# A change to a kernel

A Trainium2 kernel in raw Bass. Each change is traced through the code before it is run; then its result is given, and at the end why.

## The inputs

From the reference program:

~~~python
kernel_name = 'mk_decoder_preln_d2_seqx_r8_7fb845'
~~~

The reference program's inputs, by name, type and shape:

~~~text
x: float32 [64, 64, 256]
ctx_2048: float32 [64, 64, 256]
L0_attn_mu_r: float32 [256]
L0_attn_mu_k: float32 [256]
L0_attn_mu_v: float32 [256]
L0_attn_wkv_w: float32 [256]
L0_attn_wkv_u: float32 [256]
L0_attn_Wr: float32 [256, 256]
L0_attn_Wk: float32 [256, 256]
L0_attn_Wv: float32 [256, 256]
L0_attn_Wo: float32 [256, 256]
L0_xattn_w_in: float32 [192, 64]
L0_xattn_b_in: float32 [192]
L0_xattn_w_out: float32 [64, 64]
L0_xattn_b_out: float32 [64]
L0_xattn_w_ct: float32 [64, 64]
L0_xattn_b_ct: float32 [64]
L0_ffn_w_gate_up: float32 [2048, 256]
L0_ffn_w_proj: float32 [256, 1024]
L1_attn_Wq: float32 [256, 256]
L1_attn_bq: float32 [256]
L1_attn_Wk: float32 [256, 256]
L1_attn_bk: float32 [256]
L1_attn_Wv: float32 [256, 256]
L1_attn_bv: float32 [256]
L1_attn_Wo: float32 [256, 256]
L1_attn_bo: float32 [256]
L1_ffn_Wr: float32 [256, 8]
L1_ffn_Wg: float32 [8, 256, 256]
L1_ffn_Wu: float32 [8, 256, 256]
L1_ffn_Wd: float32 [8, 256, 256]
~~~

## The kernel

This version passes the check below. Parts that the changes do not touch are left out, as marked.

~~~python
from contextlib import ExitStack
import numpy as np
import concourse.bass as bass
from concourse import mybir
F32 = mybir.dt.float32
BF16 = mybir.dt.bfloat16
ALU = mybir.AluOpType
ACT = mybir.ActivationFunctionType
AX = mybir.AxisListType
P = 128
SEQS, T, D = 64, 64, 256
PAIRS = SEQS * T // P
NT = D // P
S2 = P // T
HW = 8
HD = T // HW
NH = 16
# ... lines 18 to 21 left out
GROUP = 64
E8 = 8
PARTS_R = 2
REGION = SEQS * T // PARTS_R
BLOCKS = 2 * REGION // P + E8 - 1
EPS_LN = 1e-5
EPS_F32 = float(np.finfo(np.float32).eps)
# ... lines 29 to 34 left out
C_EPS = C_LOWER + E8 * E8
C_MHALF = C_EPS + 1
C_ONE = C_MHALF + 1
C_BEFORE = C_ONE + 1
C_ONES = C_BEFORE + P
C_UPTO = C_ONES + P
C_STARTS = C_UPTO + 64
# ... lines 42 to 48 stand in the diff
    c[:, C_ID:C_ID + P] = np.eye(P)
    for h in range(8):
        c[row // DH == h, C_H16 + h] = DH ** -0.5
    for mt in range(NT):
        i = mt * P + row[:, None]
        j = mt * BAND + np.arange(WIN)[None, :]
        c[:, C_BAND + mt * WIN:C_BAND + (mt + 1) * WIN] = np.where(abs(i - j) <= BAND, 0.0, -BIG)
    c[:, C_CAUSAL:C_CAUSAL + T] = np.where(np.arange(T)[None, :] <= row[:, None] % T, 0.0, -BIG)
    i, j = np.divmod(np.arange(E8 * E8), E8)
    c[:, C_LOWER:C_LOWER + E8 * E8] = (j < i).astype(np.float32)[None, :]
    c[:, C_EPS] = EPS_LN
    c[:, C_MHALF] = -0.5
    c[:, C_ONE] = 1.0
    c[:, C_BEFORE:C_BEFORE + P] = np.triu(np.ones((P, P)), 1)
    c[:, C_ONES:C_ONES + P] = 1.0
# ... lines 64 to 71 stand in the diff
def wait(eng, sem, value):
    if isinstance(value, int) and value <= 0:
        return
    eng.wait_ge(sem, value)
def over(eng, n, step):
    step(0, 0, True, False)
# ... lines 78 to 83 left out
def by_parity(i, u, each=16):
    return ((i - u) * (each // 2)) + each if not isinstance(i, int) else (i // 2 + 1) * each
def broadcast_row(dram, offset, n):
    return bass.AP(dram.tensor, offset, [[0, P], [1, n]])
def by_tile(to, vector):
    return [(to[:, t:t + 1], vector[t * P:(t + 1) * P].rearrange("(p a) -> p a", a=1)) for t in range(NT)]
class Core:
    def __init__(self, nc, ctx):
# ... lines 92 to 95 left out
        self.c = self.sb("const_sb", [P, C_ALL])
        self.ps = ctx.enter_context(nc.psum_tensor("ps", [P, 8, 512], F32))
# ... lines 98 to 100 left out
    def sb(self, name, shape, dt=F32, ctx=None):
        return (ctx or self.ctx).enter_context(self.nc.sbuf_tensor(name, shape, dt))
    def sem(self, name):
        self.sems.append(self.nc.alloc_semaphore(name=name))
        return self.sems[-1]
# ... lines 106 to 110 left out
def normalise(nc, v, core, out, p, width=1):
    last = None
    for w in range(width):
        last = nc.vector.tensor_scalar(out[:, w, :] if width > 1 else out,
                                       core.x[:, p + w, :], core.stat[:, p + w, 0:1],
                                       core.stat[:, p + w, 1:2], ALU.subtract, ALU.mult)
    return last
class Finish:
    def __init__(self, core, name, ctx):
        self.core = core
# ... lines 121 to 124 left out
        self.made = core.sem(f"{name}_made")
        self.rstd = core.sem(f"{name}_rstd")
    def statistics(self, nc, v, p, u):
        v.wait_ge(self.made, nth(p, 3, 1))
        nc.vector.bn_stats(self.bst[:], self.xnew[u][:]).then_inc(self.made, 1)
        v.wait_ge(self.made, nth(p, 3, 2))
        nc.vector.tensor_scalar(self.core.x[:, p, :], self.xnew[u][:], 1.0, None, ALU.mult)
        nc.vector.bn_aggr(self.agg[:], self.bst[:]).then_inc(self.made, 1)
    def reciprocal_std(self, nc, g, p):
        g.wait_ge(self.made, nth(p, 3, 3))
# ... lines 135 to 141 left out
def begin_loads(core, name, loads):
    landed = core.nc.alloc_semaphore(name=name)
    with core.nc.Block() as block:
        @block.sync
        def _(sp):
            for to, of in loads:
                sp.dma_start(to, of).then_inc(landed, 16)
    return landed, 16 * len(loads)
def load_x(core, x_dram, const_dram, first, others, zeros, tiles):
    nc = core.nc
    parts, each = 4, PAIRS // 4
    with ExitStack() as ctx:
        bst = core.sb("load_bst", [P, PAIRS, 6], ctx=ctx)
        var = core.sb("load_var", [P, PAIRS], ctx=ctx)
        landed = [core.sem(f"load_x{i}") for i in range(parts)]
        consts, cleared = core.sem("load_constants"), core.sem("load_cleared")
# ... lines 158 to 160 left out
        rows = x_dram.rearrange("(n s) t d -> (s t) n d", s=S2)
# ... lines 162 to 164 left out
        with nc.Block() as block:
            @block.sync
            def _(sp):
                sp.dma_start(core.c[:], const_dram).then_inc(consts, 16)
                for to, of in first:
                    sp.dma_start(to, of).then_inc(weights[0], 16)
# ... lines 171 to 180 left out
            def _(a):
                for i in range(parts):
                    a.dma_start(core.x[:, i * each:(i + 1) * each, :],
                                rows[:, i * each:(i + 1) * each, :]).then_inc(landed[i], 16)
                for i in range(1, len(tiles), 2):
                    a.wait_ge(turned, i + 1)
                    to, of = copy_tile(i)
                    nc.scalar.activation(to, of, ACT.Copy).then_inc(copied[1], 1)
            @block.vector
            def _(v):
                for z in zeros:
                    nc.vector.memset(z, 0.0).then_inc(cleared, 1)
                for p in range(PAIRS):
                    if p % each == 0:
                        v.wait_ge(landed[p // each], 16)
# ... lines 196 to 203 left out
            def _(g):
                g.wait_ge(cleared, len(zeros))
                for to, of in others:
                    g.dma_start(to, of).then_inc(weights[1], 16)
# ... lines 208 to 214 left out
def wide_attention(core, name, ctx_dram, w=None):
    nc, c, ps = core.nc, core.c, core.ps
    banded = w is not None
    NHS = S2 * HW
# ... lines 219 to 226 left out
    ROWS = 6
    PARTS = 3
    R_MAX = 96
    MX = HW * NT
    with ExitStack() as ctx:
        def sb(n, shape, dt=F32):
            return core.sb(f"{name}_{n}", shape, dt, ctx=ctx)
        def sem(n):
            return core.sem(f"{name}_{n}")
        def per_buffer(n):
            return [[sem(f"{n}{u}{s}") for s in range(S2)] for u in range(2)]
# ... lines 238 to 240 left out
        parts = sb("parts", [P, 2, PARTS, D], BF16)
        rest = sb("rest", [P, 2, D])
        scratch = [core.nc.dram_tensor(f"{name}_rows{u}", (2, P, ROWS, D), BF16).ap() for u in range(2)]
        qp = [[sb(f"qp{u}{s}", [P, HW, D], BF16) for s in range(S2)] for u in range(2)]
        kp = [[sb(f"kp{u}{s}", [P, HW, D], BF16) for s in range(S2)] for u in range(2)]
# ... lines 246 to 255 left out
        on = sb("on", [P, D])
# ... lines 257 to 280 left out
        with nc.Block() as block:
            @block.sync
            def _(sp):
                def load_context(p, u):
                    if banded:
                        wait(sp, gated, 2 * (p - 1))
                        to = enc[u][:]
                    else:
                        wait(sp, v_made, p - 1)
                        to = qk[u][:, 1, :]
                    sp.dma_start(to, ctx_dram.rearrange("(n s) t d -> n (s t) d", s=S2)[p]).then_inc(landed[u], 16)
                def store(p, u):
                    sp.wait_ge(left_over, 2 * (p + 1))
                    at = 0
                    for part, n in Q_ROWS:
                        src = parts[:, 0, part, :].rearrange("p (a d) -> p a d", a=1).broadcast_to([P, n, D])
                        sp.dma_start(scratch[u][0, :, at:at + n, :], src).then_inc(stored[u], 16)
                        at += n
                    at = 0
                    for n in K_ROWS:
                        sp.dma_start(scratch[u][1, :, at:at + n, :], parts[:, 1, 0:n, :]).then_inc(stored[u], 16)
                        at += n
                def place(p, u, s):
                    if s == 0:
                        sp.wait_ge(stored[u], by_parity(p, u, 96))
                    else:
                        wait(sp, scores_t, idx(p - 2, HW * (s + 1)))
                    for m, to in enumerate((qp, kp)):
                        for a in range(QUADS // 2):
                            src = scratch[u][m].rearrange("(g h d) r x -> h (d r) g x", g=QUAD, h=QUADS)[s * QUADS // 2 + a]
                            sp.dma_start(to[u][s][0:ROWS * HD, a * QUAD:(a + 1) * QUAD, :], src).then_inc(placed[u][s], 16)
                def place_maxima(p, u, s):
                    sp.wait_ge(max_kept, run(p, s) + 1)
                    for part in range(PARTS):
                        row = qp[u][s][R_MAX + part:R_MAX + part + 1, :, :].rearrange("a h (m n) -> a (h m) n", n=P)
                        sp.dma_start(row, mrow[s][part * MX:(part + 1) * MX, :]).then_inc(rows_in[u][s], 16)
# ... lines 317 to 332 left out
                sp.wait_ge(preset, 1)
# ... lines 334 to 708 left out
def gated_mlp(core, name, chunks, gate_w, up_w, down_w, router=None, out_dram=None, landed=None):
    nc, c, ps = core.nc, core.c, core.ps
    moe = router is not None
    C = chunks
    BANK_G, BANK_D, BANK_X, BANK_L = 0, 2, 4, 5
    TURN, EVAC, ROUTE = (2, 3, 4) if moe else (0, 0, 2)
    with ExitStack() as ctx:
        def sb(n, shape, dt=F32):
            return core.sb(f"{name}_{n}", shape, dt, ctx=ctx)
        def sem(n):
            return core.sem(f"{name}_{n}")
# ... lines 720 to 726 left out
        if moe:
# ... lines 728 to 734 left out
            logits, routed, route_exp, added = sem("logits"), sem("routed"), sem("route_exp"), sem("added")
            left = [sem(f"out_left{u}") for u in range(2)]
            ROUTED = 12
        else:
            parts = [sb(f"parts{u}", [P, 3, NT, P], BF16) for u in range(2)]
# ... lines 740 to 744 left out
            squared, summed, ms_made, inv_made = sem("squared"), sem("summed"), sem("ms"), sem("inv")
# ... lines 746 to 749 left out
        with nc.Block() as block:
            @block.tensor
            def _(pe):
# ... lines 753 to 758 left out
                def gate_up(p, u, j):
# ... lines 760 to 763 left out
                    rows = [xt[u][:, kt, :] for kt in range(NT)] if moe else [parts[u][:, n, kt, :] for n in range(3) for kt in range(NT)]
# ... lines 765 to 820 left out
            def _(a):
                def keep_x(p, u):
# ... lines 823 to 826 left out
                    to = xt[u if moe else 0]
# ... lines 828 to 857 left out
            def _(v):
# ... lines 859 to 868 left out
                def first_rest(p, u):
                    v.wait_ge(x_ready, p + 1)
                    wait(v, left_over, 2 * p)
                    nc.vector.tensor_tensor(rest[:], xt[0][:], parts[u][:, 0, :, :], ALU.subtract).then_inc(left_over, 1)
                def last_part(p, u):
                    v.wait_ge(rounded, p + 1)
                    nc.vector.tensor_tensor(parts[u][:, 2, :, :], rest[:], parts[u][:, 1, :, :], ALU.subtract).then_inc(left_over, 1)
                def add_expert(p, u, j):
                    v.wait_ge(downed, idx(p, j) + 1)
                    if j == 0:
                        v.wait_ge(routed, nth(p, ROUTED, ROUTED))
                        wait(v, left[u], by_parity(p - 2, u) if not isinstance(p, int) or p >= 2 else 0)
                        old = core.x[:, p, :]
                    else:
                        v.wait_ge(added, idx(p, j))
                        old = acc[u][:]
                    nc.vector.scalar_tensor_tensor(out=acc[u][:], in0=ps[:, BANK_D + j % 2, 0:D], scalar=wt[u][:, j:j + 1],
                                                   in1=old, op0=ALU.mult, op1=ALU.add).then_inc(added, 1)
# ... lines 887 to 911 left out
                def mean_square(p):
                    v.wait_ge(summed, p + 1)
                    nc.vector.tensor_scalar(ms[:], ps[:, BANK_L, 0:1], 1.0 / FF, 4 * EPS_F32, ALU.mult, ALU.add).then_inc(ms_made, 1)
                def new_x(p, u):
                    v.wait_ge(inv_made, p + 1)
                    v.wait_ge(downed, idx(p, C))
                    nc.vector.scalar_tensor_tensor(out=fin.xnew[u][:], in0=ps[:, BANK_D + u, 0:D], scalar=inv[:],
                                                   in1=core.x[:, p, :], op0=ALU.mult, op1=ALU.add).then_inc(fin.made, 1)
# ... lines 920 to 964 left out
            if moe:
                @block.sync
                def _(sp):
                    def step(p, u, first, last):
                        sp.wait_ge(added, idx(p, C))
                        sp.dma_start(out_dram.rearrange("(n s) t d -> n (s t) d", s=S2)[p], acc[u][:]).then_inc(left[u], 16)
                    over(sp, PAIRS, step)
                    for u in range(2):
                        sp.wait_ge(left[u], 16 * (PAIRS // 2))
            else:
                @block.gpsimd
                def _(g):
                    def step(p, u, first, last):
                        for j in range(C):
# ... lines 979 to 982 left out
                            if j == 0:
                                wait(g, summed, p)
# ... lines 985 to 995 left out
WIDE = 1024
TERNARY_SETS = 2 * FF // P * D // WIDE + NT * FF // WIDE
def load_ternary(core, ctx, w_gu, w_proj):
    nat = core.sb("tern_rows", [P, TERNARY_SETS, WIDE], ctx=ctx)
    loads, gu_sets = [], TERNARY_SETS - NT
    for i in range(TERNARY_SETS):
        if i < gu_sets:
            rows = WIDE // D
            src = w_gu.rearrange("(r p) d -> p r d", p=P)[:, i * rows:(i + 1) * rows, :]
# ... lines 1005 to 1008 left out
def ternary_weights(core, ctx, nat, landed):
    nc, ps = core.nc, core.ps
# ... lines 1011 to 1015 left out
    with ExitStack() as stage:
        sb = lambda n, shape, dt=F32: core.sb(f"tern_{n}", shape, dt, ctx=stage)
        half = sb("half", [P, sets, wide], BF16)
        quant = sb("quant", [P, sets, wide], BF16)
        total, thr, nthr = (sb(n, [P, wide // GROUP]) for n in ("total", "thr", "nthr"))
        scale = sb("scale", [P, wide // GROUP], BF16)
        up, dn, q = (sb(n, [P, wide], BF16) for n in ("up", "dn", "q"))
# ... lines 1023 to 1025 left out
        halved, steps, added, turned, copied, id_made = (
            core.sem(f"tern_{n}") for n in ("halved", "steps", "added", "turned", "copied", "ident"))
        tiles = []
        for r in range(gu_rows):
            for kt in range(NT):
                at = r * D + kt * P
                tiles.append((gu_t[:, kt, r * P:(r + 1) * P], at // wide, at % wide))
# ... lines 1033 to 1038 left out
        with nc.Block() as block:
            @block.vector
            def _(v):
                nc.vector.tensor_copy(ident[:], core.ident).then_inc(id_made, 1)
                for i in range(sets):
                    done = lambda k: v.wait_ge(steps, nth(i, PER, k))
                    v.wait_ge(halved, i + 1)
                    nc.vector.tensor_reduce(total[:], groups(half[:, i, :]), AX.X, ALU.add, apply_absolute_value=True).then_inc(steps, 1)
                    done(1)
                    nc.vector.tensor_scalar(scale[:], total[:], 1.0 / GROUP, floor, ALU.mult, ALU.max).then_inc(steps, 1)
# ... lines 1049 to 1057 left out
                    wait(v, added, 2 * (i - 1))
                    nc.vector.tensor_tensor(groups(wh[i % 2][:]), groups(q[:]), spread(scale[:]), ALU.mult).then_inc(steps, 1)
            @block.gpsimd
            def _(g):
                for i in range(sets):
                    g.wait_ge(steps, nth(i, PER, PER))
                    wait(g, added, 2 * i)
                    nc.gpsimd.tensor_tensor(diff[:], wh[i % 2][:], half[:, i, :], ALU.subtract).then_inc(added, 1)
                    g.wait_ge(added, 2 * i + 1)
                    nc.gpsimd.tensor_tensor(quant[:, i, :], half[:, i, :], diff[:], ALU.add).then_inc(added, 1)
            @block.tensor
            def _(pe):
                pe.wait_ge(id_made, 1)
                for n, (_, i, at) in enumerate(tiles):
                    pe.wait_ge(added, 2 * (i + 1))
                    wait(pe, copied, n - 7)
                    nc.tensor.transpose(ps[:, n % 8, 0:P // 2].bitcast(BF16), quant[:, i, at:at + P], ident[:]).then_inc(turned, 1)
# ... lines 1075 to 1090 left out
            loads.append((gu[:, t, :, m * D:(m + 1) * D], of[:, t * P:(t + 1) * P, :].rearrange("e k f -> k e f")))
        loads.append((down[:, t, :, :], wd[:, t * P:(t + 1) * P, :].rearrange("e k f -> k e f")))
    return (router, gu, down), loads
ROWS = BLOCKS * P
ROW = D + 2
CLEAR = 13
# ... lines 1097 to 1103 stand in the diff
        @block.gpsimd
        def _(g):
            nc.gpsimd.memset(zero[:].rearrange("p a d -> p (a d)"), 0.0).then_inc(made, 1)
            g.wait_ge(made, 1)
            nc.gpsimd.tensor_copy(zero[:, :, D:D + 1], core.c[:, C_SPARE:C_SPARE + CLEAR].rearrange("p (a b) -> p a b", b=1)).then_inc(made, 1)
        @block.sync
        def _(sp):
            sp.wait_ge(made, 2)
            for h in range(PARTS_R):
# ... lines 1113 to 1131 stand in the diff
    TURNED = {i + 1: [PP + i] for i in range(PP)}
    LOGITS = {i + 2: [PP + i] for i in range(PP)}
    FULL = {(k + 1) * G + 1: PER + k for k in range(PER)}
    EXPS = {n + 1: g for n, g in FULL.items()}
    RANKS = {n + 2: g for n, g in FULL.items()}
    PLACES = {n + 3: g for n, g in FULL.items()}
# ... lines 1138 to 1143 stand in the diff
        def sem(n):
            return core.sem(f"{name}_{n}")
        row = [sb(f"row{k}", [P, PAIRS, ROW]) for k in range(2)]
        xt = [sb(f"xt{u}", [P, NT, P]) for u in range(2)]
        z, ex, prob, rank, chosen, wts, t1, t2 = (
            sb(n, [P, G, E8]) for n in ("z", "ex", "prob", "rank", "chosen", "wts", "t1", "t2"))
        sel, first, second = (sb(n, [P, GROUPS, G, E8]) for n in ("sel", "first", "second"))
        s1, s2 = (sb(n, [P, PP, E8]) for n in ("s1", "s2"))
        start = [sb(f"start{k}", [P, PP]) for k in range(2)]
# ... lines 1153 to 1155 left out
        at = [sb(f"at{k}", [P, PAIRS], I32) for k in range(2)]
        tokens, over_start, n_blocks, upto, ends = (
            sb("tokens", [P, E8]), sb("over_start", [P, E8, REGION // P]), sb("n_blocks", [P, E8]),
            sb("upto", [P, E8, E8]), sb("ends", [P, E8]))
        begin = sb("begin", [P, E8])
        past, expert_f, expert_c = sb("past", [P, BLOCKS, E8]), sb("expert_f", [P, BLOCKS]), sb("expert_c", [P, BLOCKS])
        expert = [sb(f"expert{h}", [P, BLOCKS], I32) for h in range(PARTS_R)]
        xb = [sb(f"xb{r}", [P, ROW]) for r in range(RB)]
        to = [sb(f"to{r}", [P, 1], I32) for r in range(RB)]
        xbt = [sb(f"xbt{u}", [P, NT, P]) for u in range(2)]
        th = [sb(f"tanh{u}", [P, D]) for u in range(2)]
# ... lines 1167 to 1173 stand in the diff
        counted, tabled = sem("counted"), sem("tabled")
        scattered = [sem(f"scattered{h}") for h in range(PARTS_R)]
# ... lines 1176 to 1185 stand in the diff
                order.append(("block", n + 3))
            order += [("pair", p) for p in TURNED.get(n, [])]
        turn = {what: k for k, what in enumerate(order)}
        kept_before = {}
        for k, (what, i) in enumerate(order):
            kept_before[k] = (sum(w == "pair" for w, _ in order[:k]), sum(w == "block" for w, _ in order[:k]))
# ... lines 1192 to 1197 left out
                    pe.wait_ge(xb_kept, blocks)
        with nc.Block() as block:
            @block.sync
            def _(sp):
                def load_block(n):
# ... lines 1203 to 1226 stand in the diff
                    k = turn["pair", p]
                    pe.wait_ge(normed, p + 1)
                    bank_free(pe, k)
                    for kt in range(NT):
                        mm = nc.tensor.transpose(ps[:, BANK_X + k % 2, kt * P:(kt + 1) * P], row[0][:, p, kt * P:(kt + 1) * P], core.ident)
# ... lines 1232 to 1255 left out
                def count(part):
                    last = (part + 1) * PER - 1
                    pe.wait_ge(routed, ROUTED * (last + 1))
                    n = 0
                    for q in range(part * PER, last + 1):
                        for i in range(G):
                            n += 1
                            mm = nc.tensor.matmul(ps[:, BANK_P, 0:E8], c[:, C_ONES:C_ONES + P], sel[:, q, i, :], start=(n == 1), stop=(n == PP))
                    mm.then_inc(counted, 1)
                def turn_block(n):
                    k = turn["block", n]
                    pe.wait_ge(xb_in[n % RB], 16 * (n // RB + 1))
                    bank_free(pe, k)
                    for kt in range(NT):
                        mm = nc.tensor.transpose(ps[:, BANK_X + k % 2, kt * P:(kt + 1) * P], xb[n % RB][:, kt * P:(kt + 1) * P], core.ident)
                    mm.then_inc(turned, 1)
                def gate_up(n):
# ... lines 1273 to 1275 left out
                    for kt in range(NT):
                        mm = nc.tensor.matmul(ps[:, BANK_G + n % 2, :], xbt[n % 2][:, kt, :], gu[:, kt, bass.ds(e, 1), :].rearrange("p a f -> p (a f)"),
# ... lines 1278 to 1286 left out
                def down_product(n, e):
                    pe.wait_ge(h_kept, n + 1)
                    wait(pe, y_kept, n)
                    for ft in range(NT):
                        mm = nc.tensor.matmul(ps[:, BANK_D, 0:D], ht[n % 2][:, ft, :], down[:, ft, bass.ds(e, 1), :].rearrange("p a f -> p (a f)"),
                                              start=(ft == 0), stop=(ft == NT - 1))
                    mm.then_inc(downed, 1)
                def expert_of(n):
                    part, b = of(n)
                    if b == 0:
                        pe.wait_ge(tabled, TABLE * part + 9)
                    return pe.value_load(expert[part][0:1, b:b + 1], min_val=0, max_val=E8 - 1)
                turn_x(0)
                pe.wait_ge(*landed)
                for p in range(PP):
                    if p + 1 < PP:
# ... lines 1303 to 1328 left out
            def _(a):
                def copy_row(p):
                    a.wait_ge(normed, p + 1)
                    nc.scalar.activation(row[1][:, p, 0:D], row[0][:, p, 0:D], ACT.Copy).then_inc(copied, 1)
# ... lines 1333 to 1353 left out
                for p in range(PP):
# ... lines 1355 to 1374 left out
            def _(v):
                tt = nc.vector.tensor_tensor
                wide = lambda t: t[:].rearrange("p (i a) -> p i a", a=1).broadcast_to([P, G, E8])
                rows = lambda bank: ps[:, bank, 0:G * E8].rearrange("p (i e) -> p i e", e=E8)
                table8 = lambda at_: c[:, at_:at_ + E8 * E8].rearrange("p (i j) -> p i j", i=E8)
                def normalise_x(p):
                    normalise(nc, v, core, row[0][:, p, 0:D], p).then_inc(normed, 1)
                def less_maximum(g):
                    did = lambda k: v.wait_ge(routed, ROUTED * g + k)
                    v.wait_ge(logits, G * (g + 1))
                    nc.vector.tensor_reduce(lmax[:], rows(BANK_L), AX.X, ALU.max).then_inc(routed, 1)
                    did(1)
                    tt(z[:], rows(BANK_L), wide(lmax), ALU.subtract).then_inc(routed, 1)
                def ranks(g):
# ... lines 1389 to 1394 left out
                    tt(prob[:], ex[:], wide(rsum), ALU.mult).then_inc(routed, 1)
# ... lines 1396 to 1399 left out
                    tt(beats[:], of_j, of_i, ALU.is_gt).then_inc(routed, 1)
                    tt(ties[:], of_j, of_i, ALU.is_equal).then_inc(routed, 1)
                    did(7)
                    tt(ties[:], ties[:], lower, ALU.mult).then_inc(routed, 1)
                    did(8)
                    tt(beats[:], beats[:], ties[:], ALU.add).then_inc(routed, 1)
# ... lines 1406 to 1411 left out
                    tt(chosen[:], prob[:], sel[:, g, :, :], ALU.mult).then_inc(routed, 1)
                def choices(g):
# ... lines 1414 to 1419 left out
                    tt(second[:, g, :, :], sel[:, g, :, :], first[:, g, :, :], ALU.subtract).then_inc(routed, 1)
                    did(15)
                    tt(wts[:], chosen[:], wide(rcsum), ALU.mult).then_inc(routed, 1)
                    did(17)
                    tt(t1[:], wts[:], first[:, g, :, :], ALU.mult).then_inc(routed, 1)
                    tt(t2[:], wts[:], second[:, g, :, :], ALU.mult).then_inc(routed, 1)
                    did(18)
                    nc.vector.tensor_reduce(row[0][:, mine, D + 1], t1[:], AX.X, ALU.add).then_inc(routed, 1)
                    did(19)
                    nc.vector.tensor_reduce(row[1][:, mine, D + 1], t2[:], AX.X, ALU.add).then_inc(routed, 1)
                    v.wait_ge(placed, g + 1)
                    did(20)
                    tt(t1[:], rows(BANK_P), first[:, g, :, :], ALU.mult).then_inc(routed, 1)
                    did(21)
                    tt(t2[:], rows(BANK_P), second[:, g, :, :], ALU.mult).then_inc(routed, 1)
# ... lines 1435 to 1438 left out
                def block_table(part):
                    did = lambda k: v.wait_ge(tabled, TABLE * part + k)
                    starts = c[:, C_STARTS:C_STARTS + REGION // P].rearrange("p (a i) -> p a i", a=1).broadcast_to([P, E8, REGION // P])
                    number = c[:, C_BLOCK:C_BLOCK + BLOCKS]
                    of_part = lambda t: t[:, part * PER:(part + 1) * PER, :, :].rearrange("p q i e -> p (q i) e")
                    mine = slice(part * PP, (part + 1) * PP)
                    v.wait_ge(counted, part + 1)
                    nc.vector.tensor_copy(tokens[:], ps[:, BANK_P, 0:E8]).then_inc(tabled, 1)
                    did(1)
                    tt(over_start[:], tokens[:].rearrange("p (e a) -> p e a", a=1).broadcast_to([P, E8, REGION // P]), starts, ALU.is_gt).then_inc(tabled, 1)
# ... lines 1449 to 1451 left out
                    tt(upto[:], table8(C_UPTO), n_blocks[:].rearrange("p (a e) -> p a e", a=1).broadcast_to([P, E8, E8]), ALU.mult).then_inc(tabled, 1)
# ... lines 1453 to 1455 left out
                    tt(past[:], number.rearrange("p (b a) -> p b a", a=1).broadcast_to([P, BLOCKS, E8]),
                       ends[:].rearrange("p (a e) -> p a e", a=1).broadcast_to([P, BLOCKS, E8]), ALU.is_ge).then_inc(tabled, 1)
# ... lines 1458 to 1462 left out
                    nc.vector.tensor_copy(expert[part][:], expert_c[:]).then_inc(tabled, 1)
                    tt(begin[:], ends[:], n_blocks[:], ALU.subtract).then_inc(tabled, 1)
                    did(10)
                    by_pair = begin[:].rearrange("p (a e) -> p a e", a=1).broadcast_to([P, PP, E8])
                    tt(s1[:], of_part(first), by_pair, ALU.mult).then_inc(tabled, 1)
                    tt(s2[:], of_part(second), by_pair, ALU.mult).then_inc(tabled, 1)
# ... lines 1469 to 1477 left out
                    nc.vector.tensor_copy(at[0][:, mine], start[0][:]).then_inc(tabled, 1)
                    did(16)
                    nc.vector.tensor_copy(at[1][:, mine], start[1][:]).then_inc(tabled, 1)
                def make_hidden(n):
                    v.wait_ge(tanhed, n + 1)
                    wait(v, h_turned, n - 1)
                    nc.vector.scalar_tensor_tensor(out=tg[n % 2][:], in0=th[n % 2][:], scalar=1.0, in1=ps[:, BANK_G + n % 2, 0:D],
                                                   op0=ALU.add, op1=ALU.mult).then_inc(hidden, 1)
                    v.wait_ge(hidden, 2 * n + 1)
# ... lines 1487 to 1497 stand in the diff
                for g in range(PER):
                    less_maximum(g)
                    ranks(g)
                    choices(g)
                block_table(0)
                make_hidden(0)
                for n in range(N):
# ... lines 1505 to 1510 left out
                    if n in EXPS:
                        less_maximum(EXPS[n])
                    if n in RANKS:
                        ranks(RANKS[n])
                    if n in CHOICES:
# ... lines 1516 to 1522 stand in the diff
                    g.wait_ge(copied, p + 1)
# ... lines 1524 to 1547 stand in the diff
                        for p in range(PP + 2 * (n - MOVED), PP + 2 * (n - MOVED) + 2):
                            scatter(p)
def time_mixing(core, name, weights, mu, decay, bonus):
    nc, ps = core.nc, core.ps
    wr, wk, wv, wo = weights
    UNITS = PAIRS // 2
    Q = 2 * S2
    R = NT * Q
    L = T + 1
    NEG = -1e38
    BANK_X, BANK_R, BANK_K, BANK_V, BANK_O = 0, 1, 2, 3, 4
# ... lines 1559 to 1563 left out
    with ExitStack() as ctx:
        def sb(n, shape, dt=F32):
            return core.sb(f"{name}_{n}", shape, dt, ctx=ctx)
        def sem(n):
            return core.sem(f"{name}_{n}")
# ... lines 1569 to 1587 left out
        out_mm, made, rstd = sem("out_mm"), sem("made"), sem("rstd")
        now = lambda t: t[:, :, 1:L]
        before = lambda t: t[:, :, 0:T]
        flat = lambda t: t[:].rearrange("p r l -> p (r l)")
        rows = lambda bank: ps[:, bank, :].rearrange("p (r t) -> p r t", t=T)
        def there(q):
            return not (isinstance(q, int) and q >= UNITS)
        with nc.Block() as block:
            @block.tensor
            def _(pe):
# ... lines 1598 to 1615 left out
                def output(q, u):
                    pe.wait_ge(sums, nth(q, SUMS, 8))
                    wait(pe, made, nth(q - 1, 4, 1))
# ... lines 1619 to 1634 left out
            def _(a):
                def keep_x(q, u):
                    a.wait_ge(x_turned, q + 1)
                    nc.scalar.activation(now(xt[u]), rows(BANK_X), ACT.Copy).then_inc(x_ready, 1)
                def keep_products(q, u):
                    a.wait_ge(projected, q + 1)
                    wait(a, diffs, nth(q - 2, DIFFS, 4))
                    nc.scalar.activation(now(kp[u]), rows(BANK_K), ACT.Copy).then_inc(kept, 1)
                    wait(a, share, nth(q - 2, SHARE, 1))
                    nc.scalar.activation(vk[u][:], rows(BANK_V), ACT.Copy).then_inc(kept, 1)
                    wait(a, sums, nth(q - 2, SUMS, 6))
                    nc.scalar.activation(er[u][:], rows(BANK_R), ACT.Exp, scale=-1.0).then_inc(kept, 1)
# ... lines 1647 to 1678 left out
            def _(v):
                def tt(out, x0, x1, op):
                    return nc.vector.tensor_tensor(out, x0, x1, op)
                def mix(q, u):
                    v.wait_ge(x_ready, q + 1)
                    tt(dx[:], now(xt[u]), before(xt[u]), ALU.subtract).then_inc(mixed, 1)
# ... lines 1685 to 1703 left out
                def recurrence(q, u):
# ... lines 1705 to 1707 left out
                    tt(now(ev), now(e2b), vk[u][:], ALU.mult).then_inc(sums, 1)
# ... lines 1709 to 1714 left out
                    tt(n1[:], e1[:], before(aa), ALU.mult).then_inc(sums, 1)
                    did(4)
                    v.wait_ge(share, nth(q, SHARE, 1))
                    tt(num[:], n1[:], n2[:], ALU.add).then_inc(sums, 1)
                def ratio(q, u):
# ... lines 1720 to 1726 left out
                    tt(y[u][:], flat(num), flat(rd), ALU.mult).then_inc(sums, 1)
                def new_x(q, u):
                    did = lambda k: v.wait_ge(made, nth(q, 4, k))
                    v.wait_ge(out_mm, q + 1)
                    tt(xnew[u][:], ps[:, BANK_O, :].rearrange("p (w d) -> p w d", w=2), core.x[:, bass.ds(2 * q, 2), :], ALU.add).then_inc(made, 1)
# ... lines 1732 to 1734 left out
                    ins.then_inc(made, 1)
# ... lines 1736 to 1739 left out
                    ins.then_inc(made, 1)
                def keep(q):
                    v.wait_ge(rstd, nth(q, 2, 2))
                    nc.vector.tensor_scalar(core.stat[:, bass.ds(2 * q, 2), 0:1], agg[:, :, 0:1], 1.0, None, ALU.mult)
                    nc.vector.tensor_scalar(core.stat[:, bass.ds(2 * q, 2), 1:2], rs[:, :, 1:2], 1.0, None, ALU.mult).then_inc(made, 1)
# ... lines 1745 to 1783 left out
            def _(g):
                def tt(out, x0, x1, op):
                    return nc.gpsimd.tensor_tensor(out, x0, x1, op)
                def differences(q, u):
                    g.wait_ge(maxima, 2 * q + 1)
                    wait(g, exps, nth(q - 1, EXPS, 1))
                    tt(a1[:], before(top), now(top), ALU.subtract).then_inc(diffs, 1)
                    wait(g, exps, nth(q - 1, EXPS, 2))
                    tt(a2[:], now(kp[u]), now(top), ALU.subtract).then_inc(diffs, 1)
                    g.wait_ge(maxima, 2 * q + 2)
                    wait(g, exps, nth(q - 1, EXPS, 3))
                    tt(b1[:], before(top), pm[:], ALU.subtract).then_inc(diffs, 1)
                    wait(g, exps, nth(q - 1, EXPS, 4))
                    tt(b2[:], now(kp[u]), pm[:], ALU.subtract).then_inc(diffs, 1)
                def pool_share(q, u):
                    g.wait_ge(exps, nth(q, EXPS, 4))
                    wait(g, sums, nth(q - 1, SUMS, 5))
                    tt(n2[:], e2[:], vk[u][:], ALU.mult).then_inc(share, 1)
                    g.wait_ge(sums, nth(q, SUMS, 3))
                    tt(d1[:], e1[:], before(bb), ALU.mult).then_inc(share, 1)
                    g.wait_ge(share, nth(q, SHARE, 2))
                    tt(den[:], d1[:], e2[:], ALU.add).then_inc(share, 1)
                def reciprocal_std(q):
                    g.wait_ge(made, nth(q, 4, 3))
# ... lines 1808 to 1819 left out
def causal_attention(core, name, weights, b_q, b_k, b_v, b_o):
    nc, c, ps = core.nc, core.c, core.ps
# ... lines 1822 to 1824 left out
    BANK_X, BANK_QK, BANK_V, BANK_S, BANK_T, BANK_O = 0, 1, 2, 3, 5, 7
    SM = 5
    with ExitStack() as ctx:
        def sb(n, shape, dt=F32):
            return core.sb(f"{name}_{n}", shape, dt, ctx=ctx)
        def sem(n):
            return core.sem(f"{name}_{n}")
# ... lines 1832 to 1839 left out
        top, total, rtotal = (sb(n, [P, NH]) for n in ("top", "total", "rtotal"))
        prt = sb("prt", [P, HP, P])
        on = sb("on", [P, D])
# ... lines 1843 to 2073 left out
def decoder(nc, i, out):
    with ExitStack() as ctx:
        core = Core(nc, ctx)
# ... lines 2077 to 2091 left out
        with ExitStack() as stage:
            regions, cleared = clear_regions(core, stage)
# ... lines 2094 to 2096 left out
        with ExitStack() as own:
            rows, loads = load_ternary(core, own, i['L0_ffn_w_gate_up'], i['L0_ffn_w_proj'])
# ... lines 2099 to 2125 left out
~~~

## The check

Each version is built for the chip and then run in the instruction-level simulator with its race detector on. The run must end, and the outputs must be finite and agree with the reference within bounds. A version can fail by a data race, a semaphore race, a deadlock, NaN or inf, wrong values, a read of memory that it has not written, or a refusal by the build. The simulator fills memory that was never written with NaN and refuses most reads of bytes that still belong to an earlier tile.

## Change 1, to the kernel above

~~~diff
--- before.py
+++ after.py
@@ -42,7 +42,7 @@
 C_BLOCK = C_STARTS + REGION // P
 C_SPARE = C_BLOCK + BLOCKS
 C_TOKEN = C_SPARE + 13
-C_ALL = C_TOKEN + PAIRS // PARTS_R
+C_ALL = C_TOKEN + 2 * (PAIRS // PARTS_R)
 def constant_table():
     c = np.zeros((P, C_ALL), np.float32)
     row = np.arange(P)
@@ -64,8 +64,10 @@
     c[:, C_UPTO:C_UPTO + E8 * E8] = (j <= i).astype(np.float32)[None, :]
     c[:, C_STARTS:C_STARTS + REGION // P] = np.arange(REGION // P) * P
     c[:, C_BLOCK:C_BLOCK + BLOCKS] = np.arange(BLOCKS)
-    c[:, C_SPARE:C_SPARE + CLEAR] = REGION + (row[:, None] * CLEAR + np.arange(CLEAR)[None, :]) % P
-    c[:, C_TOKEN:C_TOKEN + PAIRS // PARTS_R] = row[:, None] + P * np.arange(PAIRS // PARTS_R)[None, :]
+    c[:, C_SPARE:C_SPARE + CLEAR] = 2 * REGION + (row[:, None] * CLEAR + np.arange(CLEAR)[None, :]) % P
+    pp = PAIRS // PARTS_R
+    for k in range(2):
+        c[:, C_TOKEN + k * pp:C_TOKEN + (k + 1) * pp] = k * REGION + row[:, None] * pp + np.arange(pp)[None, :]
     return c
 def nth(run, per, k):
     return run * per + k
@@ -1097,7 +1099,7 @@
 def clear_regions(core, ctx):
     nc = core.nc
     x_in = [nc.dram_tensor(f"moe_rows_in{h}", (ROWS, ROW), F32).ap() for h in range(PARTS_R)]
-    total = [nc.dram_tensor(f"moe_total{h}", (REGION + P, D), F32).ap() for h in range(PARTS_R)]
+    y_out = [nc.dram_tensor(f"moe_rows_out{h}", (2 * REGION + P, D), F32).ap() for h in range(PARTS_R)]
     zero = core.sb("region_zero", [P, CLEAR, ROW], ctx=ctx)
     made, cleared = nc.alloc_semaphore(name="region_zero_made"), nc.alloc_semaphore(name="region_cleared")
     with nc.Block() as block:
@@ -1113,19 +1115,18 @@
                 for at in range(0, ROWS, P * CLEAR):
                     to = x_in[h][at:at + P * CLEAR, :].rearrange("(p a) d -> p a d", a=CLEAR)
                     sp.dma_start(to, zero[:]).then_inc(cleared, 16)
-                sp.dma_start(total[h][REGION:REGION + P, :], zero[:, 0, 0:D]).then_inc(cleared, 16)
-    return (x_in, total), (cleared, 16 * PARTS_R * (ROWS // (P * CLEAR) + 1))
+    return (x_in, y_out), (cleared, 16 * PARTS_R * (ROWS // (P * CLEAR)))
 def routed_experts(core, name, experts, regions, out_dram, landed):
     nc, c, ps = core.nc, core.c, core.ps
     router, gu, down = experts
-    x_in, total = regions
+    x_in, y_out = regions
     PP = PAIRS // PARTS_R
     G = 8
     GROUPS = PAIRS // G
     PER = PP // G
     N = PARTS_R * BLOCKS
     BANK_G, BANK_X, BANK_H, BANK_D, BANK_L, BANK_P = 0, 2, 4, 5, 6, 7
-    RB = 6
+    RB = 5
     ROUTED, TABLE = 25, 18
     I32 = mybir.dt.int32
     NORMED = {i: [PP + i] for i in range(PP)}
@@ -1138,6 +1139,9 @@
     CHOICES = {n + 4: g for n, g in FULL.items()}
     COUNT = max(CHOICES) + 1
     MOVED = COUNT + 2
+    QUARTERS = 4
+    EACH = PP // QUARTERS
+    SUMMED = {BLOCKS + 8 + 2 * i: i for i in range(PP)}
     with ExitStack() as ctx:
         def sb(n, shape, dt=F32):
             return core.sb(f"{name}_{n}", shape, dt, ctx=ctx)
@@ -1167,7 +1171,7 @@
         tg = [sb(f"tg{u}", [P, D]) for u in range(2)]
         h = [sb(f"h{u}", [P, D]) for u in range(2)]
         ht = [sb(f"ht{u}", [P, NT, P]) for u in range(2)]
-        yb = [sb(f"yb{r}", [P, D]) for r in range(4)]
+        yb = [sb(f"yb{r}", [P, D]) for r in range(RB)]
         numbered, normed, copied, x_kept, logits = (sem(n) for n in ("numbered", "normed", "copied", "x_kept", "logits"))
         turned, xb_kept = sem("turned"), sem("xb_kept")
         routed, route_exp, placed = sem("routed"), sem("route_exp"), sem("placed")
@@ -1176,10 +1180,13 @@
         xb_in = [sem(f"xb_in{r}") for r in range(RB)]
         gu_made, tanhed, hidden = (sem(n) for n in ("gate_up", "tanh", "hidden"))
         h_turned, h_kept, downed, y_kept = (sem(n) for n in ("h_turned", "h_kept", "down", "y_kept"))
-        begun = [sem(f"total_begun{h}") for h in range(PARTS_R)]
-        to_made, added, left = sem("to_made"), sem("added"), sem("out_left")
+        sent = [sem(f"y_sent{r}") for r in range(RB)]
+        y_in = [[sem(f"y_in{h}_{q}") for q in range(QUARTERS)] for h in range(PARTS_R)]
+        to_made, summed, left = sem("to_made"), sem("summed"), sem("out_left")
         def of(n):
             return divmod(n, BLOCKS)
+        def uses(n, r):
+            return (n - r + RB - 1) // RB
         order = [("pair", p) for p in range(PP)] + [("block", n) for n in range(3)]
         for n in range(N):
             if n + 3 < N:
@@ -1203,24 +1210,30 @@
                     part, b = of(n)
                     if b == 0:
                         sp.wait_ge(scattered[part], 2 * 16 * PP)
-                    wait(sp, added, 16 * (n - RB + 1))
+                    wait(sp, sent[n % RB], 16 * (n // RB))
                     sp.dma_start(xb[n % RB][:], x_in[part][b * P:(b + 1) * P, :]).then_inc(xb_in[n % RB], 16)
-                def store_out(part):
-                    sp.wait_ge(added, 16 * BLOCKS * (part + 1))
-                    rows = out_dram.rearrange("n t d -> (n t) d")
-                    for q in range(4):
-                        each = REGION // 4
-                        sp.dma_start(rows[part * REGION + q * each:part * REGION + (q + 1) * each, :].rearrange("(a b) d -> a (b d)", b=4),
-                                     total[part][q * each:(q + 1) * each, :].rearrange("(a b) d -> a (b d)", b=4)).then_inc(left, 16)
-                for part in range(PARTS_R):
-                    sp.dma_start(total[part][0:REGION, :].rearrange("(n q) d -> q n d", q=P),
-                                 core.x[:, part * PP:(part + 1) * PP, :]).then_inc(begun[part], 16)
+                def load_outputs(part):
+                    for r in range(RB):
+                        sp.wait_ge(sent[r], 16 * uses((part + 1) * BLOCKS, r))
+                    for q in range(QUARTERS):
+                        for k in range(2):
+                            of_plane = y_out[part][k * REGION:(k + 1) * REGION, :].rearrange("(p i) d -> p i d", p=P)
+                            sp.dma_start(row[k][:, part * PP + q * EACH:part * PP + (q + 1) * EACH, 0:D],
+                                         of_plane[:, q * EACH:(q + 1) * EACH, :]).then_inc(y_in[part][q], 16)
+                def store_out(part, q):
+                    at = part * PP + q * EACH
+                    sp.wait_ge(summed, 2 * (at + EACH))
+                    sp.dma_start(out_dram.rearrange("(n s) t d -> (s t) n d", s=S2)[:, at:at + EACH, :], core.x[:, at:at + EACH, :]).then_inc(left, 16)
                 for n in range(N):
                     load_block(n)
-                    if n == BLOCKS + RB:
-                        store_out(0)
-                store_out(1)
-                sp.wait_ge(left, 16 * 4 * PARTS_R)
+                    if n == BLOCKS + 5:
+                        load_outputs(0)
+                    if n - 3 in SUMMED and SUMMED[n - 3] % EACH == EACH - 1:
+                        store_out(0, SUMMED[n - 3] // EACH)
+                load_outputs(1)
+                for q in range(QUARTERS):
+                    store_out(1, q)
+                sp.wait_ge(left, 16 * QUARTERS * PARTS_R)
             @block.tensor
             def _(pe):
                 def turn_x(p):
@@ -1487,11 +1500,18 @@
                     tt(h[n % 2][:], tg[n % 2][:], ps[:, BANK_G + n % 2, D:2 * D], ALU.mult).then_inc(hidden, 1)
                 def keep_y(n):
                     v.wait_ge(downed, n + 1)
-                    wait(v, added, 16 * (n - 3))
-                    nc.vector.tensor_scalar(yb[n % 4][:], ps[:, BANK_D, 0:D], xb[n % RB][:, D + 1:D + 2], None, ALU.mult).then_inc(y_kept, 1)
-                ids = c[:, C_TOKEN:C_TOKEN + PP].rearrange("p (n a) -> p n a", a=1)
+                    wait(v, sent[n % RB], 16 * (n // RB))
+                    nc.vector.tensor_scalar(yb[n % RB][:], ps[:, BANK_D, 0:D], xb[n % RB][:, D + 1:D + 2], None, ALU.mult).then_inc(y_kept, 1)
+                def add_up(p):
+                    part, i = divmod(p, PP)
+                    if i % EACH == 0:
+                        v.wait_ge(y_in[part][i // EACH], 32)
+                    tt(core.x[:, p, :], core.x[:, p, :], row[0][:, p, 0:D], ALU.add).then_inc(summed, 1)
+                    v.wait_ge(summed, 2 * p + 1)
+                    tt(core.x[:, p, :], core.x[:, p, :], row[1][:, p, 0:D], ALU.add).then_inc(summed, 1)
                 for part in range(PARTS_R):
                     for k in range(2):
+                        ids = c[:, C_TOKEN + k * PP:C_TOKEN + (k + 1) * PP].rearrange("p (n a) -> p n a", a=1)
                         nc.vector.tensor_copy(row[k][:, part * PP:(part + 1) * PP, D:D + 1], ids).then_inc(numbered, 1)
                 for p in range(PP):
                     normalise_x(p)
@@ -1516,7 +1536,11 @@
                         choices(CHOICES[n])
                     if n == COUNT + 1:
                         block_table(1)
+                    if n in SUMMED:
+                        add_up(SUMMED[n])
                 keep_y(N - 1)
+                for p in range(PP, PAIRS):
+                    add_up(p)
             @block.gpsimd
             def _(g):
                 def scatter(p):
@@ -1524,24 +1548,21 @@
                     for k in range(2):
                         g.indirect_dma_start(x_in[p // PP], bass.IndirectOffsetOnAxis(ap=at[k][:, p:p + 1], axis=0), row[k][:, p, :], None,
                                              ).then_inc(scattered[p // PP], 16)
-                def add(n):
+                def send(n):
                     part, b = of(n)
                     g.wait_ge(xb_in[n % RB], 16 * (n // RB + 1))
-                    wait(g, added, 16 * (n - RB + 1))
+                    wait(g, sent[n % RB], 16 * (n // RB))
                     nc.gpsimd.tensor_copy(to[n % RB][:], xb[n % RB][:, D:D + 1]).then_inc(to_made, 1)
-                    if b == 0:
-                        g.wait_ge(begun[part], 16)
                     g.wait_ge(to_made, n + 1)
                     g.wait_ge(y_kept, n + 1)
-                    wait(g, added, 16 * n)
-                    g.indirect_dma_start(total[part], bass.IndirectOffsetOnAxis(ap=to[n % RB][:, 0:1], axis=0), yb[n % 4][:], None,
-                                         compute_op=ALU.add).then_inc(added, 16)
+                    g.indirect_dma_start(y_out[part], bass.IndirectOffsetOnAxis(ap=to[n % RB][:, 0:1], axis=0), yb[n % RB][:], None,
+                                         ).then_inc(sent[n % RB], 16)
                 g.wait_ge(numbered, 2 * PARTS_R)
                 g.wait_ge(tabled, TABLE)
                 for p in range(PP):
                     scatter(p)
                 for n in range(N):
-                    add(n)
+                    send(n)
                     if n == MOVED:
                         g.wait_ge(tabled, 2 * TABLE)
                     if MOVED <= n < MOVED + PP // 2:
~~~

### Trace

1. The diff, hunk by hunk.
 - `C_ALL` grows by 16 columns (64 bytes a partition).
 - The spare ids become `2 * REGION + ...`. The token ids become two runs of 16 columns, `k * REGION + row * pp + i`.
 - `clear_regions`: DRAM `total` (REGION + P rows) becomes `y_out` (2 * REGION + P rows). The zero store into `total` goes, and the count drops by one DMA per part.
 - `RB` goes from 6 to 5, which affects `xb`, `to`, `xb_in`.
 - `QUARTERS`, `EACH` and `SUMMED` are new.
 - `yb` goes from 4 to `RB` buffers. Semaphores `begun` and `added` go; `sent[r]`, `y_in[h][q]` and `summed` come.
 - SP: `load_block` waits on `sent`; `load_outputs` and `store_out(part, q)` are placed in the block loop.
 - VectorE: `keep_y` waits on `sent`; `add_up` is new; `ids` depends on k.
 - GpSimd: `add` (an accumulating scatter, one at a time) becomes `send` (a plain scatter).

2. Constants. `REGION` = 4096 / 2 = 2048, `PAIRS` = 32, `PP` = 16, `BLOCKS` = 4096 / 128 + 7 = 39, `N` = 78, `EACH` = 4. `ROWS` = 4992 and P * CLEAR = 1664, so three clearing DMAs per part. The returned count `16 * PARTS_R * (ROWS // (P * CLEAR))` = 96 equals the DMAs issued.

3. Do the ids match the read back? A row of pair column i, partition p, choice k carries k * 2048 + 16 p + i. `load_outputs` views plane k as `"(p i) d -> p i d", p=P`, so partition p, index i is row 16 p + i of that plane. These agree. The largest spare id is 4096 + 127 = 4223, inside 4224 rows. Every real row of both planes is sent once, since each token has a first and a second choice. `ids` is written for both parts before `numbered` reaches 4, and `g.wait_ge(numbered, 2 * PARTS_R)` holds. This closes.

4. Buffer turnover with RB = 5. `load_block(n)` waits `sent[n % RB]` to reach `16 * (n // RB)`: for n = 5 it is 16, so send 0 has landed; for n = 44 it is slot 4 at 128, i.e. sends 4, 9, ..., 39. Send n follows `y_kept` n + 1, so `keep_y` has read the old `xb`, and the product it scales has passed through the transpose of that block. `yb` is rewritten only after `sent[n % RB]` shows the earlier DMA in that slot landed, and `to` likewise. Each slot has its own semaphore, with one DMA in flight on it, as the Trainium skill's DMA page advises. This closes.

5. Can the smaller ring stall the tensor queue? Block n + 3 is turned three blocks ahead, and its load needs send n - 2, where the old ring needed send n - 3. Send n - 2 needs `down_product(n - 2)` and `keep_y(n - 2)`. The PE's main loop order is left out, so its exact place cannot be fixed. Nothing printed makes a cycle.

6. `load_outputs(0)`, called after `load_block(44)`. It waits `16 * uses(39, r)`: r = 0 gives 43 // 5 = 8 (0, 5, ..., 35), r = 4 gives 39 // 5 = 7 (4, ..., 34). These counts are exact, because a slot's next send waits for the preceding one. It overwrites `row[k][:, 0:16, 0:D]`. The scatters that read them are complete, because SP passed `sp.wait_ge(scattered[part], 2 * 16 * PP)` at n = 0, and the router transposes precede those scatters through the routing. Each `y_in` semaphore gets two DMAs and is waited at the full 32. This closes.

7. `add_up`. The keys of `SUMMED` are 39 + 8 + 2i, i.e. 47 for i = 0 up to 77 for i = 15, all below 78, so VectorE adds all 16 pairs of part 0 inside its loop. The second add waits `2 * p + 1`, which is exactly the first add's increment. The operands are two SBUF tensors starting at partition 0, which is legal. Pairs 16 to 31 follow the loop. `summed` reaches 64.

8. `store_out(0, q)` on SP. The call is `if n - 3 in SUMMED and SUMMED[n - 3] % EACH == EACH - 1`. The values that qualify are 3, 7, 11 and 15, with these keys and trips:
 - value 3: key 53, SP trip n = 56, quarter 0. It waits `summed` >= 8, given by VectorE trip 53; block 56, turned for that trip, is already requested.
 - value 7: key 61, trip 64, quarter 1.
 - value 11: key 69, trip 72, quarter 2.
 - value 15: key 77, trip n = 80, quarter 3.
 SP's loop is `for n in range(N)` with N = 78, so its last trip is n = 77, where n - 3 = 74 is not a key. Trip 80 does not exist.

9. Is quarter 3 of part 0 stored elsewhere? After the loop come `load_outputs(1)` and `for q in range(QUARTERS): store_out(1, q)`, all with part 1. No other printed `store_out` call names part 0. So three stores are issued for part 0 and four for part 1: 7 * 16 = 112 increments of `left`.

10. The closing wait is `sp.wait_ge(left, 16 * QUARTERS * PARTS_R)` = 128. `left` is incremented only in `store_out`, so it stops at 112. SP waits for ever and the Block does not end. The result does not depend on timing. Columns 12 to 15 of `out_dram` also stay unwritten, but the run does not reach a comparison.

11. The removed serialisation. `wait(g, added, 16 * n)` is gone, so up to five sends may be in flight. Their real rows are distinct. Spare ids are r % 128 within a block, so two padded blocks can write the same spare rows of `y_out[part]` unordered; the Trainium skill's DMA page says that DMAs of one queue are not ordered in completion. At least one pair of nearby padded blocks is likely among the trailing ones. Those rows are never loaded, so values do not suffer. Whether this overlap through run-time offsets is reported is not settled by the printed lines; it is a possible fault.

12. Space. `xb` loses 1032 bytes, `yb` gains 1024 and the constants gain 64, so the growth is small.

13. Weighing. The missing fourth store of part 0 is certain on every schedule: 112 against 128. The overlapping writes to the spare rows come earlier in time but only as a possible report. The forecast is a hang at the end of the routed-expert block, with SP waiting on `left`.

Verdict before the run: it deadlocks (chance of passing: 3 in 100).

### Result

The version failed with a data race.

~~~text
RaceCondition: Single-core race (core 0)
WRITE(moe_rows_out0) without proper synchronization with prior op WRITE(moe_rows_out0) that updates moe_y_sent0 to 128, but this WRITE only waited on moe_y_sent0 >= 112 since its last clear or decrement (128 increments before that are not counted). Both are SDMA packets (numbered per (queue, engine) ring, over the whole run, in the order their producers registered them): prior is packet #119 on SWDGE queue 0 (qPoolDynamic) engine 8; current is packet #120 on SWDGE queue 0 (qPoolDynamic) engine 8: same ring (engine 8), but no packet from #119 up to (not including) #120 carries DMB or WB, and a  [cut]
Prior Instruction I-17731 :  PL DMACopy out=[dt.float32@moe_rows_out0_set:[[256, 4224], [1, 256]]] in=[dt.float32@moe_yb0_set:[[256, 128], [1, 256]], dt.int32@moe_to0_set:[[1, 128], [1, 1]], R[Pool_last_index_17729]] queue=qPoolDynamic mode=Copy oob_is_err=True cce_op=AluOpType.bypass single_packet=False ant_dge_precooked=False  update:S[moe_y_sent0]+=16
Current Instruction I-17739 :  PL DMACopy out=[dt.float32@moe_rows_out0_set:[[256, 4224], [1, 256]]] in=[dt.float32@moe_yb1_set:[[256, 128], [1, 256]], dt.int32@moe_to1_set:[[1, 128], [1, 1]], R[Pool_last_index_17737]] queue=qPoolDynamic mode=Copy oob_is_err=True cce_op=AluOpType.bypass single_packet=False ant_dge_precooked=False  update:S[moe_y_sent1]+=16
~~~

## Trying a fix

Step 11 found it. `moe_y_sent0` at 128 is the send of block 35; the send of block 36, on `moe_y_sent1`, had waited only for 112, block 30, and shares spare rows of `moe_rows_out0`. The message is cut mid-sentence. Steps 8 to 10 add the missing store behind it.

~~~diff
--- before.py
+++ after.py
@@ -65,5 +65,5 @@
     c[:, C_STARTS:C_STARTS + REGION // P] = np.arange(REGION // P) * P
     c[:, C_BLOCK:C_BLOCK + BLOCKS] = np.arange(BLOCKS)
-    c[:, C_SPARE:C_SPARE + CLEAR] = 2 * REGION + (row[:, None] * CLEAR + np.arange(CLEAR)[None, :]) % P
+    c[:, C_SPARE:C_SPARE + CLEAR] = 2 * REGION + row[:, None] * CLEAR + np.arange(CLEAR)[None, :]
     pp = PAIRS // PARTS_R
     for k in range(2):
@@ -1100,5 +1100,5 @@
     nc = core.nc
     x_in = [nc.dram_tensor(f"moe_rows_in{h}", (ROWS, ROW), F32).ap() for h in range(PARTS_R)]
-    y_out = [nc.dram_tensor(f"moe_rows_out{h}", (2 * REGION + P, D), F32).ap() for h in range(PARTS_R)]
+    y_out = [nc.dram_tensor(f"moe_rows_out{h}", (2 * REGION + P * CLEAR, D), F32).ap() for h in range(PARTS_R)]
     zero = core.sb("region_zero", [P, CLEAR, ROW], ctx=ctx)
     made, cleared = nc.alloc_semaphore(name="region_zero_made"), nc.alloc_semaphore(name="region_cleared")
@@ -1231,4 +1231,5 @@
                     if n - 3 in SUMMED and SUMMED[n - 3] % EACH == EACH - 1:
                         store_out(0, SUMMED[n - 3] // EACH)
+                store_out(0, QUARTERS - 1)
                 load_outputs(1)
                 for q in range(QUARTERS):
~~~

Spare ids now repeat only every 13 blocks, while a send has waited for every send at least five blocks back, so sends in flight share no row. The largest id, 5759, lies inside 5760 rows. The added store waits for `summed` 32, given on VectorE trip 77, and brings `left` to 128. The remaining risk is the PE order in left-out lines with the ring of five, or a fault not yet reached; DRAM growth is small. Chance of passing: 85 in 100.

The patched version passed the check.

The run confirms that both mends pass together; neither was tested alone, and nothing was run on a chip. Distinct spare rows cure the overlap without an added wait. Part 0's last quarter is stored only after the block loop; change 1 meant to store it inside the loop but never issued that store. "Steps 8 to 10 add the missing store" is false: they find it missing, and the patch adds it.

## Why change 1 failed

The deciding rule is that sharing one DMA ring does not order a write after an earlier write. A wait for the earlier DMA's full completion count, before the later DMA is issued, does. The Trainium skill's page "DMA: Bandwidth & Descriptors" says the same.

The shared rows come from `% P` and from the one `zero` tile that clears every 1664 = 13 × 128 rows. The kernel before the change shared spare rows too; the removed `wait(g, added, 16 * n)` protected them.

A chip would not be harmed by this race: `load_outputs` reads only rows 0 to 4095.

The trace in hindsight. Step 11 reached the lines but left the matter "a possible fault", and step 13 ranked it below the hang. Neither counted the padding. A part has 39 × 128 − 4096 = 896 unfilled rows, and every padded block has its padding at the end, so any two padded blocks share id 4096 + 127. With one empty block, block 38 collides with block 37 if that is empty or a padded tail. The wait of a send on `sent` does not cover the send just before it, and these writes come well before the end of the block loop.

Step 8 holds on recount: key 77 would need trip 80, and the last trip is 77. Steps 9 and 10 hold too, with `left` at 112 of 128. No run showed that hang, because the race stopped the simulator first. The patched version does not have it: `store_out(0, QUARTERS - 1)` after the loop is the eighth store.

To carry over. When a chain of scatters into DRAM loses its one-at-a-time wait, work out which rows two sends in flight can both name, dump rows included. The checker reports unordered writes even to rows that nothing reads.
